# A change to a kernel

A Trainium2 kernel in raw Bass. Each change is traced through the code before it is run; then its result is given, and at the end why.

## The inputs

From the reference program:

~~~python
kernel_name = 'mk_adaln_d1_jaxref_r8_d3ca7a'
~~~

The reference program's inputs, by name, type and shape:

~~~text
L0_attn_x: float32 [4, 512, 128]
L0_attn_Wq: float32 [128, 128]
L0_attn_bq: float32 [128]
L0_attn_Wk: float32 [128, 128]
L0_attn_bk: float32 [128]
L0_attn_Wv: float32 [128, 128]
L0_attn_bv: float32 [128]
L0_ffn_gate_w: float32 [128, 8]
L0_ffn_gate_b: float32 [8]
L0_ffn_w1: float32 [8, 128, 256]
L0_ffn_b1: float32 [8, 256]
L0_ffn_w2: float32 [8, 128, 256]
L0_ffn_b2: float32 [8, 256]
L0_ffn_wg: float32 [8, 256, 256]
L0_ffn_bg: float32 [8, 256]
L0_ffn_w3: float32 [8, 256, 128]
L0_ffn_b3: float32 [8, 128]
L0_c: float32 [4, 128]
L0_wmod: float32 [128, 768]
~~~

## The kernel

This version passes the check below. Parts that the changes do not touch are left out, as marked.

~~~python
from contextlib import ExitStack
import concourse.bass as bass
from concourse import mybir
ALU = mybir.AluOpType
ACT = mybir.ActivationFunctionType
AX_X = mybir.AxisListType.X
F32 = mybir.dt.float32
F32R = mybir.dt.float32r
BF16 = mybir.dt.bfloat16
I32 = mybir.dt.int32
U32 = mybir.dt.uint32
P = 128
RING = 3
NEG = -1e30
EPS = 1e-5
def adaln_block(nc, x_in, wq_in, bq_in, wk_in, bk_in, wv_in, bv_in, gate_w_in, gate_b_in,
                w1_in, b1_in, w2_in, b2_in, wg_in, bg_in, w3_in, b3_in, c_in, wmod_in, out):
    B, T, D = x_in.shape
    E, _, F = w1_in.shape
    assert D == P and T % P == 0 and E == 8 and F == 2 * P
    J = T // P
    NB = B * J
    FC = F // P
    K2 = 2
    NR = NB * K2
    NT = (B * T * K2) // P + E - 1
    NT += -NT % RING
    NBIAS = 3 * F + D
    SCALE = 1.0 / float(D) ** 0.5
    SCORE_AT = [0, 512, 1024, 896]
    SCORES = 1280
    assert J == 4 and T == 512
    gate_rows = nc.dram_tensor("gate_rows", (B, 2, D), F32).ap()
    h2_rows = nc.dram_tensor("h2_rows", (B * T, D), F32).ap()
    y_rows = nc.dram_tensor("y_rows", (NR * P, D), F32).ap()
# ... lines 36 to 41 left out
    with ExitStack() as ctx:
        def sb(name, shape, dt=F32):
            return ctx.enter_context(nc.sbuf_tensor(name, shape, dt))
        def sem(name):
            return ctx.enter_context(nc.semaphore(name))
        psum = ctx.enter_context(nc.psum_tensor("psum", [P, 8, 512], F32))
        scores_ps = psum[:, 4:7, :].rearrange("p a n -> p (a n)")
        tiny = 320
# ... lines 50 to 52 left out
        before = sb("before", [P, P], BF16)
# ... lines 54 to 71 left out
        bqk = sb("bqk", [P, 2])
        bv_bc = sb("bv_bc", [P, P])
        gate_w = sb("gate_w", [P, E])
        gate_b = sb("gate_b", [P, E])
        raw = sb("raw", [P, NR * D])
        W12_HI, W12_LO, WG_HI, WG_LO = 0, 2 * F, 4 * F, (4 + FC) * F
        W3_AT = (4 + 2 * FC) * F
        BIAS_AT = W3_AT + FC * D
        REC = BIAS_AT + NBIAS
# ... lines 81 to 84 left out
        ga = sb("ga", [P, B, P])
# ... lines 86 to 88 left out
        mv = sb("mv", [P, 2, NB, 2])
        ln_v = sb("ln_v", [P, 2, NB])
        rs0 = sb("rs0", [P, 2, NB])
        newt_a = sb("newt_a", [P, 2, NB])
        newt_b = sb("newt_b", [P, 2, NB])
        rstd = sb("rstd", [P, 2, NB])
        nmr = sb("nmr", [P, 2, NB])
        norms = sb("norms", [P, 2, 2, J, P])
        xn, xn2 = norms[:, 0], norms[:, 1]
        ht = sb("ht", [P, T])
        ht_hi = sb("ht_hi", [P, T], F32R)
        ht_lo = sb("ht_lo", [P, T], F32R)
        qk_hi = sb("qk_hi", [P, 2, T], F32R)
        qk_lo = sb("qk_lo", [P, 2, T], F32R)
        v = sb("v", [P, 2, J, P])
        ex = sb("ex", [P, SCORES])
        mx = sb("mx", [P, 1])
        gmx = sb("gmx", [1, 1])
        nbias = sb("nbias", [P, 1])
        rowsum = sb("rowsum", [P, 1])
        rinv = sb("rinv", [P, 1])
        att = sb("att", [P, J, P])
        h2 = sb("h2", [P, 2, J, P])
        h2t = sb("h2t", [P, T])
        logits = sb("logits", [P, NB, E])
# ... lines 114 to 132 left out
        tile_f = sb("tile_f", [P, NR])
        lane_i = sb("lane_i", [P, NR], I32)
        lane_f = sb("lane_f", [P, NR])
        lane_hot = sb("lane_hot", [P, NR, P], BF16)
        tile_hot = ex[:, 0:NR * NT].rearrange("p (n t) -> p n t", t=NT)
        row_val = norms[:, :, :, :, :].rearrange("p a b j d -> p (a b j d)")[:, 0:NR * NT].bitcast(BF16) \
            .rearrange("p (n a t) -> p n a t", a=2, t=NT)
# ... lines 140 to 161 left out
        x_loaded = [sem(f"x_loaded{b}") for b in range(B)]
# ... lines 163 to 181 left out
        gates_loaded = sem("gates_loaded")
# ... lines 183 to 185 left out
        w_lo_ready = sem("w_lo_ready")
        var1_ready = sem("var1_ready")
        rs1_ready = sem("rs1_ready")
        norm1_step = sem("norm1_step")
        xn_ready = sem("xn_ready")
        xt_ps_ready = sem("xt_ps_ready")
        ht_ready = sem("ht_ready")
# ... lines 193 to 195 left out
        qk_hi_ready = sem("qk_hi_ready")
        qk_lo_ready = sem("qk_lo_ready")
        v_ps_ready = sem("v_ps_ready")
        v_ready = sem("v_ready")
        scores_ready = sem("scores_ready")
        mx_ready = sem("mx_ready")
        mx_t_ready = sem("mx_t_ready")
        gmx_ready = sem("gmx_ready")
        gmx_bc_ready = sem("gmx_bc_ready")
        nbias_ready = sem("nbias_ready")
        exp_done = sem("exp_done")
        pv_ready = sem("pv_ready")
        total_ready = sem("total_ready")
        rinv_ready = sem("rinv_ready")
        att_ready = sem("att_ready")
        x1_ready = sem("x1_ready")
        var2_ready = sem("var2_ready")
        rs2_ready = sem("rs2_ready")
        norm2_ready = sem("norm2_ready")
        xn2_ready = sem("xn2_ready")
        h2_ps_ready = sem("h2_ps_ready")
        h2_ready = sem("h2_ready")
        h2_stored = [sem(f"h2_stored{n}") for n in range(2)]
        x2t_ps_ready = sem("x2t_ps_ready")
        h2t_ready = sem("h2t_ready")
        logits_ps_ready = sem("logits_ps_ready")
        logits_ready = sem("logits_ready")
# ... lines 223 to 255 left out
        NCH = 4
        CH = E // NCH
        def weights(n):
            es = slice(n % NCH * CH, n % NCH * CH + CH)
            full = raw[:, :].rearrange("p (e n) -> p e n", e=E)[:, es]
            hi, lo = (W12_HI, W12_LO) if n < NCH else (WG_HI, WG_LO)
            return full, rec[:, es, hi:hi + 2 * F], rec[:, es, lo:lo + 2 * F]
# ... lines 263 to 315 left out
        def _(pool):
            steps = [0]
            def done(ins):
                steps[0] += 1
                ins.then_inc(const_step, 1)
                pool.wait_ge(const_step, steps[0])
# ... lines 322 to 339 left out
            nc.gpsimd.tensor_copy(kb_f[:], kb_i[:]).then_inc(iota_ready, 1)
            def weights_lo(n):
                pool.wait_ge(w12_loaded if n < NCH else wg_loaded, 32)
                pool.wait_ge(w_hi_ready, n + 1)
                full, hi, lo = weights(n)
                nc.gpsimd.tensor_tensor(lo, full, hi.bitcast(F32), ALU.subtract).then_inc(w_lo_ready, 1)
            rows = slice(J, NB)
            mv1, r0, na, nb_ = mv[:, 0, rows], rs0[:, 0, rows], newt_a[:, 0, rows], newt_b[:, 0, rows]
            step = nc.gpsimd
            pool.wait_ge(rs1_ready, 2)
            pool.wait_ge(var1_ready, 2)
            step.tensor_scalar(na, mv1[:, :, 1], EPS, None, ALU.add).then_inc(norm1_step, 1)
            pool.wait_ge(norm1_step, 1)
            step.tensor_tensor(nb_, na, r0, ALU.mult).then_inc(norm1_step, 1)
            pool.wait_ge(norm1_step, 2)
            step.tensor_tensor(na, nb_, r0, ALU.mult).then_inc(norm1_step, 1)
            pool.wait_ge(norm1_step, 3)
            step.tensor_scalar(nb_, na, -0.5, 1.5, ALU.mult, ALU.add).then_inc(norm1_step, 1)
            pool.wait_ge(norm1_step, 4)
            step.tensor_tensor(rstd[:, 0, rows], nb_, r0, ALU.mult).then_inc(norm1_step, 1)
            pool.wait_ge(norm1_step, 5)
            step.tensor_tensor(na, mv1[:, :, 0], rstd[:, 0, rows], ALU.mult).then_inc(norm1_step, 1)
            pool.wait_ge(norm1_step, 6)
            step.tensor_scalar(nmr[:, 0, rows], na, -1.0, None, ALU.mult).then_inc(norm1_step, 1)
            pool.wait_ge(norm1_step, 7)
            def normalise1(b):
                if b >= 2:
                    pool.wait_ge(xt_ps_ready, b - 1)
                for j in range(J):
                    n = b * J + j
                    ins = step.tensor_scalar(xn[:, b % 2, j], x[:, b, j], rstd[:, 0, n:n + 1], nmr[:, 0, n:n + 1],
                                             ALU.mult, ALU.add)
                ins.then_inc(xn_ready, 1)
            normalise1(1)
            normalise1(2)
            weights_lo(0)
            weights_lo(1)
            normalise1(3)
            for n in range(2, 2 * NCH):
                weights_lo(n)
            def gather(t):
                if t >= RING:
                    pool.wait_ge(m_xt_ps, t - RING + 1)
                nc.gpsimd.indirect_dma_start(
                    xg[:, t % RING], None, h2_rows,
                    bass.IndirectOffsetOnAxis(tok_i[:, t:t + 1].bitcast(U32), axis=0)).then_inc(gathered[t % RING], 16)
            def scatter(t):
                pool.wait_ge(m_y, t + 1)
                nc.gpsimd.indirect_dma_start(
                    y_rows, bass.IndirectOffsetOnAxis(row_i[:, t:t + 1].bitcast(U32), axis=0),
                    y[:, t % RING], None, bounds_check=NR * P - 1, oob_is_err=False).then_inc(scattered[t % RING], 16)
            pool.wait_ge(rows_idx_ready, 1)
            for n in range(2):
                pool.wait_ge(h2_stored[n], 16 * (B // 2))
            ahead = RING + 2
            for t in range(ahead):
# ... lines 396 to 401 left out
            def __init__(self, engine):
                self.engine = engine
                self.regs = [engine.alloc_register(f"rec_of_slot{r}") for r in range(RING)]
                self.held = {}
            def load(self, slot, t):
                self.engine.reg_load(self.regs[slot], te[0:1, bass.ds(t, 1)])
                self.held[slot] = self.engine.snap(self.regs[slot], min_val=0, max_val=(E - 1) * REC)
            def hold(self):
                for r in (2, 1, 0):
                    self.held[r] = self.engine.snap(self.regs[r], min_val=0, max_val=(E - 1) * REC)
            def cut(self, slot, at, n):
                return rec_all[:, bass.ds(self.held[slot] + at, n)]
        def pipeline(engine, step):
            last = NT // RING - 1
            step(-1, 1, True, True, False, False)
            step(-1, 2, True, True, True, False)
            for slot in range(RING):
                step(0, slot, True, True, True, True)
            with engine.Fori(1, last, 1) as turn:
                for slot in range(RING):
                    step(turn, slot, True, True, True, True)
            step(last, 0, True, False, True, True)
            step(last, 1, False, False, True, True)
            step(last, 2, False, False, False, True)
        @block.scalar
        def _(act):
            ac = nc.scalar.activation
            act.wait_ge(c_loaded, 16)
            ac(cs[:], c_sb[:], ACT.Silu).then_inc(silu_c_done, 1)
            nc.scalar.preload_act_table_set("natural_log_exp_and_others")
            lns = [0]
            def rsqrt_guess(layer, blocks, done):
                if lns[0] == 0:
                    act.wait_ge(consts_ready, 1)
                lns[0] += 1
                ac(ln_v[:, layer, blocks], mv[:, layer, blocks, 1], ACT.Ln, bias=eps_col[:, 0:1]).then_inc(act_step, 1)
                act.wait_ge(act_step, lns[0])
                ac(rs0[:, layer, blocks], ln_v[:, layer, blocks], ACT.Exp, scale=-0.5).then_inc(done, 1)
            def ht_take(b):
                act.wait_ge(xt_ps_ready, b + 1)
                if b == 0:
                    act.wait_ge(mod_ready, 1)
                else:
                    act.wait_ge(v_ps_ready, b)
                for h, done in ((ht_hi, ht_hi_ready), (ht, ht_ready)):
                    ac(h[:], psum[:, 0], ACT.Identity, bias=mod_t[:, 0, b:b + 1], scale=mod_t[:, 1, b:b + 1]) \
                        .then_inc(done, 1)
            def qk_round(b, n):
                act.wait_ge(qk_ps_ready, 2 * b + n + 1)
                if b == 0 and n == 0:
                    act.wait_ge(small_loaded, 80)
                if b >= 1 and n == 0:
                    act.wait_ge(scores_ready, b)
                ac(qk_hi[:, n], psum[:, 1 + n], ACT.Identity, bias=bqk[:, n:n + 1]).then_inc(qk_hi_ready, 1)
            def exps(b):
                act.wait_ge(nbias_ready, b + 1)
                if b >= 1:
                    act.wait_ge(total_ready, b)
                ac(ex[:], scores_ps[:, 0:SCORES], ACT.Exp, bias=nbias[:, 0:1], scale=SCALE,
                   accum_out=rowsum[:, 0:1]).then_inc(exp_done, 1)
            def weights_hi(n):
                act.wait_ge(w12_loaded if n < NCH else wg_loaded, 32)
                full, hi, _ = weights(n)
                ac(hi, full, ACT.Copy).then_inc(w_hi_ready, 1)
            def guess2(b):
                act.wait_ge(var2_ready, b + 1)
                rsqrt_guess(1, slice(b * J, b * J + J), rs2_ready)
            def normalise2(b):
                act.wait_ge(norm2_ready, b + 1)
                if b >= 2:
                    act.wait_ge(x2t_ps_ready, b - 1)
                for j in range(J):
                    n = b * J + j
                    ins = ac(xn2[:, b % 2, j], x[:, b, j], ACT.Identity, bias=nmr[:, 1, n:n + 1],
                             scale=rstd[:, 1, n:n + 1])
                ins.then_inc(xn2_ready, 1)
            def h2t_take(b):
                act.wait_ge(x2t_ps_ready, b + 1)
                ac(h2t[:], psum[:, 7], ACT.Identity, bias=mod_t[:, 2, b:b + 1], scale=mod_t[:, 3, b:b + 1]) \
                    .then_inc(h2t_ready, 1)
            def h2_take(b):
                act.wait_ge(h2_ps_ready, b + 1)
                if b >= 2:
                    act.wait_ge(h2_stored[b % 2], 16 * (b // 2))
                ac(h2[:, b % 2], psum[:, 0].rearrange("p (j d) -> p j d", j=J), ACT.Copy).then_inc(h2_ready, 1)
            act.wait_ge(var1_ready, 1)
            rsqrt_guess(0, slice(0, J), rs1_ready)
            act.wait_ge(var1_ready, 2)
            rsqrt_guess(0, slice(J, NB), rs1_ready)
            ht_take(0)
            qk_round(0, 0)
            qk_round(0, 1)
            weights_hi(0)
            weights_hi(1)
            for b in range(B):
                if b + 1 < B:
                    ht_take(b + 1)
                if b >= 1:
                    h2t_take(b - 1)
                if b + 1 < B:
                    qk_round(b + 1, 0)
                exps(b)
                if b + 1 < B:
                    qk_round(b + 1, 1)
                if b >= 1:
                    h2_take(b - 1)
                if b == 0:
                    weights_hi(2)
                    weights_hi(3)
                guess2(b)
                if b >= 2:
                    weights_hi(NCH + b - 2)
                normalise2(b)
            h2t_take(B - 1)
            h2_take(B - 1)
            weights_hi(NCH + 2)
            weights_hi(NCH + 3)
            act.wait_ge(gap_ready, 1)
            ac(gap_e[:], gap[:], ACT.Exp).then_inc(gap_e_ready, 1)
            nc.scalar.preload_act_table_set("silu_and_others")
            def xt_round(count):
                act.wait_ge(m_xt_ps, count)
                ac(xt_hi[:], psum[:, 0, 0:P], ACT.Copy).then_inc(m_xt_hi, 1)
            def step(turn, slot, up, nxt, mid, down):
                i = turn * RING + (slot + 2)
                if nxt:
                    xt_round(i + 2)
                if down:
                    act.wait_ge(m_st_ps, i - 1)
                    ac(st[:], psum[:, 4, 0:F], ACT.Copy).then_inc(m_st, 1)
                if up:
                    act.wait_ge(m_zt_ps, i + 1)
                    ac(zt_hi[:], psum[:, 2, 0:F], ACT.Copy).then_inc(m_zt_hi, 1)
                if mid:
                    act.wait_ge(m_gs, i)
                    ac(s[:], gs[:], ACT.Silu).then_inc(m_s, 1)
            xt_round(1)
            pipeline(act, step)
            for b in range(B):
                act.wait_ge(y_loaded[b], 16)
                for j in range(J):
                    n = b * J + j
# ... lines 544 to 546 left out
        def _(dve):
            vec = nc.vector
            steps = [0]
            def done(ins):
                steps[0] += 1
                ins.then_inc(dve_step, 1)
                dve.wait_ge(dve_step, steps[0])
            def over_j(t, b):
                return t[:, b].unsqueeze(1).to_broadcast([P, J, P])
            def variances(layer, blocks, done_sem):
                for n in blocks:
                    ins = vec.bn_stats(stats[:, layer, n], x[:, n // J, n % J])
                done(ins)
                for n in blocks:
                    ins = vec.bn_aggr(mv[:, layer, n], stats[:, layer, n])
                ins.then_inc(done_sem, 1)
            def refine(layer, b, rs_ready):
                ns = slice(b * J, b * J + J)
                r0, na, nb_ = rs0[:, layer, ns], newt_a[:, layer, ns], newt_b[:, layer, ns]
                dve.wait_ge(rs_ready, b + 1)
                done(vec.scalar_tensor_tensor(out=na, in0=mv[:, layer, ns, 1], scalar=EPS, in1=r0,
                                              op0=ALU.add, op1=ALU.mult))
                done(vec.scalar_tensor_tensor(out=nb_, in0=na, scalar=-0.5, in1=r0, op0=ALU.mult, op1=ALU.mult))
                done(vec.scalar_tensor_tensor(out=rstd[:, layer, ns], in0=nb_, scalar=1.5, in1=r0,
                                              op0=ALU.add, op1=ALU.mult))
                return vec.scalar_tensor_tensor(out=nmr[:, layer, ns], in0=mv[:, layer, ns, 0], scalar=-1.0,
                                                in1=rstd[:, layer, ns], op0=ALU.mult, op1=ALU.mult)
            def ht_rest(b):
                dve.wait_ge(ht_ready, b + 1)
                vec.tensor_tensor(ht_lo[:], ht[:], ht_hi[:].bitcast(F32), ALU.subtract).then_inc(ht_lo_ready, 1)
            def qkv_take(b):
                for n in range(2):
                    dve.wait_ge(qk_hi_ready, 2 * b + n + 1)
                    vec.scalar_tensor_tensor(out=qk_lo[:, n], in0=psum[:, 1 + n], scalar=bqk[:, n:n + 1],
                                             in1=qk_hi[:, n].bitcast(F32), op0=ALU.add, op1=ALU.subtract) \
                        .then_inc(qk_lo_ready, 1)
                dve.wait_ge(v_ps_ready, b + 1)
                if b >= 2:
                    dve.wait_ge(pv_ready, b - 1)
                vec.tensor_tensor(v[:, b % 2], psum[:, 3].rearrange("p (j d) -> p j d", j=J),
                                  bv_bc[:].unsqueeze(1).to_broadcast([P, J, P]), ALU.add).then_inc(v_ready, 1)
            def logits_take(b):
                dve.wait_ge(logits_ps_ready, b + 1)
                blocks = slice(b * J, b * J + J)
                vec.tensor_tensor(logits[:, blocks], psum[:, 1, 0:J * E].rearrange("p (j e) -> p j e", e=E),
                                  gate_b[:].unsqueeze(1).to_broadcast([P, J, E]), ALU.add).then_inc(logits_ready, 1)
                dve.wait_ge(logits_ready, b + 1)
                for n in range(b * J, b * J + J):
                    ins = vec.max(topv[:, n], logits[:, n])
                done(ins)
                for n in range(b * J, b * J + J):
                    ins = vec.max_index(topi[:, n], topv[:, n], logits[:, n])
                done(ins)
            dve.wait_ge(c_t_ps, 1)
            vec.tensor_copy(c_t[:], psum[:, 7, 0:B]).then_inc(c_t_ready, 1)
            dve.wait_ge(x_loaded[0], 16)
            variances(0, range(0, J), var1_ready)
            dve.wait_ge(var1_ready, 1)
            dve.wait_ge(mod_ps, 1)
            done(vec.tensor_copy(mod_t[:], psum[:, 3, 0:4 * B].rearrange("p (n b) -> p n b", b=B)))
# ... lines 607 to 611 left out
                ins = vec.tensor_scalar(xn[:, 0, j], x[:, 0, j], rstd[:, 0, j:j + 1], nmr[:, 0, j:j + 1],
                                        ALU.mult, ALU.add)
            ins.then_inc(xn_ready, 1)
            for b in range(1, B):
                dve.wait_ge(x_loaded[b], 16)
            variances(0, range(J, NB), var1_ready)
            dve.wait_ge(wqkv_loaded, 48)
            vec.tensor_copy(wqk_hi[:], wqk[:]).then_inc(wqk_hi_ready, 1)
            dve.wait_ge(wqk_hi_ready, 1)
            vec.tensor_tensor(wqk_lo[:], wqk[:], wqk_hi[:].bitcast(F32), ALU.subtract).then_inc(wqk_ready, 1)
            ht_rest(0)
            dve.wait_ge(gates_ps, 1)
# ... lines 624 to 628 left out
            vec.scalar_tensor_tensor(out=gates[:], in0=gate_sign[:], scalar=-1.0, in1=gates[:],
                                     op0=ALU.add, op1=ALU.mult).then_inc(gates_ready, 1)
            vec.memset(member[:, NB], 0.0)
            dve.wait_ge(small_loaded, 80)
            qkv_take(0)
            for b in range(B):
                dve.wait_ge(scores_ready, b + 1)
                vec.reduce_max(mx[:], scores_ps[:, 0:SCORES], AX_X).then_inc(mx_ready, 1)
                if b + 1 < B:
                    ht_rest(b + 1)
                dve.wait_ge(mx_t_ready, b + 1)
                vec.reduce_max(gmx[:], psum[0:1, 6, tiny:tiny + P], AX_X).then_inc(gmx_ready, 1)
                dve.wait_ge(gmx_bc_ready, b + 1)
                vec.tensor_scalar(nbias[:], psum[:, 6, tiny:tiny + 1], -SCALE, None, ALU.mult) \
                    .then_inc(nbias_ready, 1)
                if b + 1 < B:
                    qkv_take(b + 1)
                dve.wait_ge(total_ready, b + 1)
                vec.reciprocal(rinv[:], psum[:, 6, tiny:tiny + 1]).then_inc(rinv_ready, 1)
                dve.wait_ge(rinv_ready, b + 1)
                if b == 0:
                    dve.wait_ge(gates_loaded, 32)
                dve.wait_ge(pv_ready, b + 1)
                vec.scalar_tensor_tensor(out=att[:], in0=psum[:, 7].rearrange("p (j d) -> p j d", j=J),
                                         scalar=rinv[:, 0:1], in1=over_j(ga, b), op0=ALU.mult, op1=ALU.mult) \
                    .then_inc(att_ready, 1)
                dve.wait_ge(att_ready, b + 1)
                vec.tensor_tensor(x[:, b], att[:], x[:, b], ALU.add).then_inc(x1_ready, 1)
                dve.wait_ge(x1_ready, b + 1)
                variances(1, range(b * J, b * J + J), var2_ready)
                if b >= 1:
                    logits_take(b - 1)
                refine(1, b, rs2_ready).then_inc(norm2_ready, 1)
            logits_take(B - 1)
            done(vec.tensor_copy(topf[:], topi[:, :, 0:K2]))
            dve.wait_ge(iota_ready, 1)
            done(vec.tensor_tensor(chosen[:], iota_f[:, 0:E].unsqueeze(1).unsqueeze(1).to_broadcast([P, NB, K2, E]),
                                   topf[:].unsqueeze(3).to_broadcast([P, NB, K2, E]), ALU.is_equal))
            vec.tensor_tensor(member[:, 0:NB], chosen[:, :, 0], chosen[:, :, 1], ALU.add).then_inc(member_ready, 1)
            vec.tensor_tensor(gap[:], topv[:, :, 1], topv[:, :, 0], ALU.subtract).then_inc(gap_ready, 1)
            dve.wait_ge(ranks_ready, 1)
            ranks = psum[:, 7, 0:(NB + 1) * E].rearrange("p (n e) -> p n e", e=E)
# ... lines 671 to 685 left out
                                   tile_f[:].unsqueeze(2).to_broadcast([P, NR, NT]), ALU.is_equal))
            vec.tensor_scalar(row_val[:, :, 0], tile_hot, part_f[:, 0:1], None, ALU.mult)
            vec.tensor_tensor(row_val[:, :, 1], tile_hot, kb_f[:].unsqueeze(2).to_broadcast([P, NR, NT]), ALU.mult)
            for n in range(NR):
                ins = vec.tensor_scalar(lane_hot[:, n], iota_bf[:], lane_f[:, n:n + 1], None, ALU.is_equal)
            ins.then_inc(hot_ready, 1)
            done(vec.tensor_tensor(te_cmp, iota_f[0:1, 0:NT].unsqueeze(2).to_broadcast([1, NT, E]),
                                   tiles_to[0:1].unsqueeze(1).to_broadcast([1, NT, E]), ALU.is_ge))
            done(vec.tensor_reduce(te_f[:], te_cmp, AX_X, ALU.add))
            vec.tensor_scalar(te[:], te_f[:], float(E - 1), float(REC), ALU.min, ALU.mult).then_inc(te_ready, 1)
            dve.wait_ge(rows_ps_ready, 1)
            done(vec.tensor_copy(row_lo[:], psum[:, 6, 0:NT]))
# ... lines 698 to 708 left out
            def xt_rest(count):
                dve.wait_ge(m_xt_hi, count)
                vec.tensor_tensor(xt_lo[:], psum[:, 0, 0:P], xt_hi[:].bitcast(F32), ALU.subtract).then_inc(m_xt_lo, 1)
            def step(turn, slot, up, nxt, mid, down):
                i = turn * RING + (slot + 2)
                here, before_, before2 = (slot + 2) % RING, (slot + 1) % RING, slot
# ... lines 715 to 746 left out
            for b in range(B):
# ... lines 748 to 755 left out
                done(vec.tensor_tensor(att[:], att[:], over_j(gb, b), ALU.mult))
                vec.tensor_tensor(x[:, b], att[:], x[:, b], ALU.add).then_inc(out_ready, 1)
        @block.tensor
        def _(pe):
            mm = nc.tensor.matmul
            def split_product(acc, w_hi, w_lo, m_hi, m_lo, masked=False):
                mm(acc, w_hi, m_hi, start=True, stop=False)
                if masked:
                    mm(acc[:, 0:P], ident_bf[:], causal[:], start=False, stop=False, skip_group_check=True)
                mm(acc, w_hi, m_lo, start=False, stop=False)
                return mm(acc, w_lo, m_hi, start=False, stop=True)
# ... lines 767 to 776 left out
            ins.then_inc(gates_ps, 1)
            def turn_x(b):
                pe.wait_ge(xn_ready, b + 1)
                if b >= 3:
                    pe.wait_ge(h2_ready, b - 2)
                for j in range(J):
                    ins = nc.tensor.transpose(psum[:, 0, j * P:j * P + P], xn[:, b % 2, j], ident[:])
                ins.then_inc(xt_ps_ready, 1)
            def project_qk(b, n):
                if n == 0:
                    pe.wait_ge(ht_lo_ready, b + 1)
                    if b == 0:
                        pe.wait_ge(wqk_ready, 1)
                    else:
                        pe.wait_ge(qk_lo_ready, 2 * b)
                    if b >= 3:
                        pe.wait_ge(logits_ready, b - 2)
                split_product(psum[:, 1 + n], wqk_hi[:, n], wqk_lo[:, n], ht_hi[:], ht_lo[:]).then_inc(qk_ps_ready, 1)
            def project_v(b):
                if b == 0:
                    pe.wait_ge(mod_ready, 1)
                else:
                    pe.wait_ge(v_ready, b)
                for j in range(J):
                    ins = mm(psum[:, 3, j * P:j * P + P], ht[:, j * P:j * P + P], wv[:], start=True, stop=True)
                ins.then_inc(v_ps_ready, 1)
            def scores(b):
                pe.wait_ge(qk_lo_ready, 2 * b + 2)
                if b == 0:
                    pe.wait_ge(gates_ready, 1)
                else:
                    pe.wait_ge(exp_done, b)
                    pe.wait_ge(rinv_ready, b)
                for i in range(J):
                    n = T - i * P
                    acc = scores_ps[:, SCORE_AT[i]:SCORE_AT[i] + n]
                    ks, qs = slice(i * P, i * P + P), slice(i * P, T)
                    ins = split_product(acc, qk_hi[:, 1, ks], qk_lo[:, 1, ks], qk_hi[:, 0, qs], qk_lo[:, 0, qs],
                                        masked=True)
                ins.then_inc(scores_ready, 1)
            def turn_max(b):
                pe.wait_ge(mx_ready, b + 1)
                nc.tensor.transpose(psum[0:1, 6, tiny:tiny + P], mx[:], ident[:]).then_inc(mx_t_ready, 1)
            def spread_max(b):
                pe.wait_ge(gmx_ready, b + 1)
                mm(psum[:, 6, tiny:tiny + 1], ones[0:1, :], gmx[:], start=True, stop=True).then_inc(gmx_bc_ready, 1)
            def values(b):
                pe.wait_ge(exp_done, b + 1)
                mm(psum[:, 6, tiny:tiny + 1], ones[:], rowsum[:], start=True, stop=True).then_inc(total_ready, 1)
                pe.wait_ge(v_ready, b + 1)
                if b >= 1:
                    pe.wait_ge(h2t_ready, b)
                for j in range(J):
                    for i in range(j + 1):
                        at = SCORE_AT[i] + (j - i) * P
                        ins = mm(psum[:, 7, j * P:j * P + P], ex[:, at:at + P], v[:, b % 2, i],
                                 start=(i == 0), stop=(i == j))
                ins.then_inc(pv_ready, 1)
            def turn_x2(b):
                pe.wait_ge(xn2_ready, b + 1)
                for j in range(J):
                    ins = nc.tensor.transpose(psum[:, 7, j * P:j * P + P], xn2[:, b % 2, j], ident[:])
                ins.then_inc(x2t_ps_ready, 1)
            def gate(b):
                pe.wait_ge(h2t_ready, b + 1)
                pe.wait_ge(qk_lo_ready, 2 * min(b + 2, B - 1) + 1)
                if b >= 1:
                    pe.wait_ge(logits_ready, b)
                for j in range(J):
                    ins = mm(psum[:, 1, j * E:j * E + E], h2t[:, j * P:j * P + P], gate_w[:], start=True, stop=True)
                ins.then_inc(logits_ps_ready, 1)
            def turn_h2(b):
                pe.wait_ge(h2t_ready, b + 1)
                pe.wait_ge(ht_ready, min(b + 3, B))
                if b >= 1:
                    pe.wait_ge(h2_ready, b)
                for j in range(J):
                    ins = nc.tensor.transpose(psum[:, 0, j * P:j * P + P], h2t[:, j * P:j * P + P], ident[:])
                ins.then_inc(h2_ps_ready, 1)
            turn_x(0)
            project_qk(0, 0)
            project_qk(0, 1)
            project_v(0)
            for b in range(B):
                scores(b)
                if b + 1 < B:
                    turn_x(b + 1)
                if b >= 1:
                    turn_x2(b - 1)
                turn_max(b)
                if b + 1 < B:
                    project_qk(b + 1, 0)
                spread_max(b)
                if b + 1 < B:
                    project_qk(b + 1, 1)
                if b >= 1:
                    turn_h2(b - 1)
                if b + 1 < B:
                    project_v(b + 1)
                values(b)
                if b >= 1:
                    gate(b - 1)
            turn_x2(B - 1)
            gate(B - 1)
            turn_h2(B - 1)
            pe.wait_ge(member_ready, 1)
            pe.wait_ge(att_ready, B)
            ranks = psum[:, 7, 0:(NB + 1) * E]
            mm(ranks, before[:], member[:].rearrange("p n e -> p (n e)"), start=True, stop=False)
            for n in range(NB):
                mm(ranks[:, (n + 1) * E:], ones_bf[:],
                         member[:, n].unsqueeze(1).to_broadcast([P, NB - n, E]), start=False, stop=False,
                         skip_group_check=True)
            mm(ranks, ones_bf[:], member[:, NB].unsqueeze(1).to_broadcast([P, NB + 1, E]), start=False, stop=True).then_inc(ranks_ready, 1)
            pe.wait_ge(hot_ready, 1)
            for n in range(NR):
# ... lines 893 to 895 left out
            def turn_rows(slot, count, arrived):
                pe.wait_ge(gathered[slot], arrived)
                nc.tensor.transpose(psum[:, 0, 0:P], xg[:, slot], ident[:]).then_inc(m_xt_ps, 1)
            def step(turn, slot, up, nxt, mid, down):
                i = turn * RING + (slot + 2)
                here, before_, before2 = (slot + 2) % RING, (slot + 1) % RING, slot
# ... lines 902 to 949 left out
_INS = ['L0_attn_x', 'L0_attn_Wq', 'L0_attn_bq', 'L0_attn_Wk', 'L0_attn_bk', 'L0_attn_Wv', 'L0_attn_bv',
        'L0_ffn_gate_w', 'L0_ffn_gate_b', 'L0_ffn_w1', 'L0_ffn_b1', 'L0_ffn_w2', 'L0_ffn_b2', 'L0_ffn_wg',
        'L0_ffn_bg', 'L0_ffn_w3', 'L0_ffn_b3', 'L0_c', 'L0_wmod']
_OUTS = [((4, 512, 128), 'float32')]
def kernel(**inputs):
# ... lines 955 to 960 left out
    for name in _INS:
        a = _np.ascontiguousarray(inputs[name])
        arrays[f"in_{name}_dram"] = a
        args.append(nc.dram_tensor(f"in_{name}_dram", a.shape, _mybir.dt.from_np(a.dtype), kind="ExternalInput").ap())
    for i, (shape, dtype) in enumerate(_OUTS):
        dt = _mybir.dt.from_np(_np.dtype(dtype))
        args.append(nc.dram_tensor(f"out_{i}_dram", shape, dt, kind="ExternalOutput").ap())
# ... lines 968 to 972 left out
~~~

## The check

Each version is built for the chip and then run in the instruction-level simulator with its race detector on. The run must end, and the outputs must be finite and agree with the reference within bounds. A version can fail by a data race, a semaphore race, a deadlock, NaN or inf, wrong values, a read of memory that it has not written, or a refusal by the build. The simulator fills memory that was never written with NaN and refuses most reads of bytes that still belong to an earlier tile.

## Change 1, to the kernel above

~~~diff
--- before.py
+++ after.py
@@ -98,8 +98,8 @@
         ht = sb("ht", [P, T])
         ht_hi = sb("ht_hi", [P, T], F32R)
         ht_lo = sb("ht_lo", [P, T], F32R)
-        qk_hi = sb("qk_hi", [P, 2, T], F32R)
-        qk_lo = sb("qk_lo", [P, 2, T], F32R)
+        qk_hi = sb("qk_hi", [P, 2, 2, T], F32R)
+        qk_lo = sb("qk_lo", [P, 2, 2, T], F32R)
         v = sb("v", [P, 2, J, P])
         ex = sb("ex", [P, SCORES])
         mx = sb("mx", [P, 1])
@@ -133,7 +133,7 @@
         tile_f = sb("tile_f", [P, NR])
         lane_i = sb("lane_i", [P, NR], I32)
         lane_f = sb("lane_f", [P, NR])
-        lane_hot = sb("lane_hot", [P, NR, P], BF16)
+        lane_hot = raw[:, 0:NR * P // 2].bitcast(BF16).rearrange("p (n q) -> p n q", q=P)
         tile_hot = ex[:, 0:NR * NT].rearrange("p (n t) -> p n t", t=NT)
         row_val = norms[:, :, :, :, :].rearrange("p a b j d -> p (a b j d)")[:, 0:NR * NT].bitcast(BF16) \
             .rearrange("p (n a t) -> p n a t", a=2, t=NT)
@@ -343,25 +343,24 @@
                 pool.wait_ge(w_hi_ready, n + 1)
                 full, hi, lo = weights(n)
                 nc.gpsimd.tensor_tensor(lo, full, hi.bitcast(F32), ALU.subtract).then_inc(w_lo_ready, 1)
-            rows = slice(J, NB)
-            mv1, r0, na, nb_ = mv[:, 0, rows], rs0[:, 0, rows], newt_a[:, 0, rows], newt_b[:, 0, rows]
             step = nc.gpsimd
-            pool.wait_ge(rs1_ready, 2)
-            pool.wait_ge(var1_ready, 2)
-            step.tensor_scalar(na, mv1[:, :, 1], EPS, None, ALU.add).then_inc(norm1_step, 1)
-            pool.wait_ge(norm1_step, 1)
-            step.tensor_tensor(nb_, na, r0, ALU.mult).then_inc(norm1_step, 1)
-            pool.wait_ge(norm1_step, 2)
-            step.tensor_tensor(na, nb_, r0, ALU.mult).then_inc(norm1_step, 1)
-            pool.wait_ge(norm1_step, 3)
-            step.tensor_scalar(nb_, na, -0.5, 1.5, ALU.mult, ALU.add).then_inc(norm1_step, 1)
-            pool.wait_ge(norm1_step, 4)
-            step.tensor_tensor(rstd[:, 0, rows], nb_, r0, ALU.mult).then_inc(norm1_step, 1)
-            pool.wait_ge(norm1_step, 5)
-            step.tensor_tensor(na, mv1[:, :, 0], rstd[:, 0, rows], ALU.mult).then_inc(norm1_step, 1)
-            pool.wait_ge(norm1_step, 6)
-            step.tensor_scalar(nmr[:, 0, rows], na, -1.0, None, ALU.mult).then_inc(norm1_step, 1)
-            pool.wait_ge(norm1_step, 7)
+            counts = [0]
+            def refine1(first, last, ready):
+                rows = slice(first * J, last * J)
+                mv1, r0, na, nb_ = mv[:, 0, rows], rs0[:, 0, rows], newt_a[:, 0, rows], newt_b[:, 0, rows]
+                def then(ins):
+                    counts[0] += 1
+                    ins.then_inc(norm1_step, 1)
+                    pool.wait_ge(norm1_step, counts[0])
+                pool.wait_ge(var1_ready, ready)
+                pool.wait_ge(rs1_ready, ready)
+                then(step.tensor_scalar(na, mv1[:, :, 1], EPS, None, ALU.add))
+                then(step.tensor_tensor(nb_, na, r0, ALU.mult))
+                then(step.tensor_tensor(na, nb_, r0, ALU.mult))
+                then(step.tensor_scalar(nb_, na, -0.5, 1.5, ALU.mult, ALU.add))
+                then(step.tensor_tensor(rstd[:, 0, rows], nb_, r0, ALU.mult))
+                then(step.tensor_tensor(na, mv1[:, :, 0], rstd[:, 0, rows], ALU.mult))
+                then(step.tensor_scalar(nmr[:, 0, rows], na, -1.0, None, ALU.mult))
             def normalise1(b):
                 if b >= 2:
                     pool.wait_ge(xt_ps_ready, b - 1)
@@ -370,12 +369,12 @@
                     ins = step.tensor_scalar(xn[:, b % 2, j], x[:, b, j], rstd[:, 0, n:n + 1], nmr[:, 0, n:n + 1],
                                              ALU.mult, ALU.add)
                 ins.then_inc(xn_ready, 1)
+            refine1(1, 2, 2)
             normalise1(1)
+            refine1(2, B, 3)
             normalise1(2)
-            weights_lo(0)
-            weights_lo(1)
             normalise1(3)
-            for n in range(2, 2 * NCH):
+            for n in range(2 * NCH):
                 weights_lo(n)
             def gather(t):
                 if t >= RING:
@@ -450,9 +449,9 @@
                 act.wait_ge(qk_ps_ready, 2 * b + n + 1)
                 if b == 0 and n == 0:
                     act.wait_ge(small_loaded, 80)
-                if b >= 1 and n == 0:
-                    act.wait_ge(scores_ready, b)
-                ac(qk_hi[:, n], psum[:, 1 + n], ACT.Identity, bias=bqk[:, n:n + 1]).then_inc(qk_hi_ready, 1)
+                if b >= 2 and n == 0:
+                    act.wait_ge(scores_ready, b - 1)
+                ac(qk_hi[:, b % 2, n], psum[:, 1 + n], ACT.Identity, bias=bqk[:, n:n + 1]).then_inc(qk_hi_ready, 1)
             def exps(b):
                 act.wait_ge(nbias_ready, b + 1)
                 if b >= 1:
@@ -484,38 +483,38 @@
                 if b >= 2:
                     act.wait_ge(h2_stored[b % 2], 16 * (b // 2))
                 ac(h2[:, b % 2], psum[:, 0].rearrange("p (j d) -> p j d", j=J), ACT.Copy).then_inc(h2_ready, 1)
-            act.wait_ge(var1_ready, 1)
-            rsqrt_guess(0, slice(0, J), rs1_ready)
-            act.wait_ge(var1_ready, 2)
-            rsqrt_guess(0, slice(J, NB), rs1_ready)
+            def guess1(first, last, ready):
+                act.wait_ge(var1_ready, ready)
+                rsqrt_guess(0, slice(first * J, last * J), rs1_ready)
+            guess1(0, 1, 1)
+            guess1(1, 2, 2)
             ht_take(0)
+            guess1(2, B, 3)
             qk_round(0, 0)
             qk_round(0, 1)
-            weights_hi(0)
-            weights_hi(1)
-            for b in range(B):
-                if b + 1 < B:
-                    ht_take(b + 1)
-                if b >= 1:
-                    h2t_take(b - 1)
-                if b + 1 < B:
-                    qk_round(b + 1, 0)
-                exps(b)
-                if b + 1 < B:
-                    qk_round(b + 1, 1)
-                if b >= 1:
-                    h2_take(b - 1)
+            ht_take(1)
+            for b in range(B + 2):
+                if 1 <= b <= B:
+                    guess2(b - 1)
+                if b + 2 < B:
+                    ht_take(b + 2)
+                if b >= 2:
+                    h2t_take(b - 2)
                 if b == 0:
-                    weights_hi(2)
-                    weights_hi(3)
-                guess2(b)
+                    qk_round(1, 0)
+                    qk_round(1, 1)
+                if b < B:
+                    exps(b)
+                if b + 2 < B:
+                    qk_round(b + 2, 0)
+                    qk_round(b + 2, 1)
+                if 1 <= b <= B:
+                    normalise2(b - 1)
                 if b >= 2:
-                    weights_hi(NCH + b - 2)
-                normalise2(b)
-            h2t_take(B - 1)
-            h2_take(B - 1)
-            weights_hi(NCH + 2)
-            weights_hi(NCH + 3)
+                    h2_take(b - 2)
+                if b < NCH:
+                    weights_hi(2 * b)
+                    weights_hi(2 * b + 1)
             act.wait_ge(gap_ready, 1)
             ac(gap_e[:], gap[:], ACT.Exp).then_inc(gap_e_ready, 1)
             nc.scalar.preload_act_table_set("silu_and_others")
@@ -574,12 +573,13 @@
             def ht_rest(b):
                 dve.wait_ge(ht_ready, b + 1)
                 vec.tensor_tensor(ht_lo[:], ht[:], ht_hi[:].bitcast(F32), ALU.subtract).then_inc(ht_lo_ready, 1)
-            def qkv_take(b):
+            def qk_rest(b):
                 for n in range(2):
                     dve.wait_ge(qk_hi_ready, 2 * b + n + 1)
-                    vec.scalar_tensor_tensor(out=qk_lo[:, n], in0=psum[:, 1 + n], scalar=bqk[:, n:n + 1],
-                                             in1=qk_hi[:, n].bitcast(F32), op0=ALU.add, op1=ALU.subtract) \
+                    vec.scalar_tensor_tensor(out=qk_lo[:, b % 2, n], in0=psum[:, 1 + n], scalar=bqk[:, n:n + 1],
+                                             in1=qk_hi[:, b % 2, n].bitcast(F32), op0=ALU.add, op1=ALU.subtract) \
                         .then_inc(qk_lo_ready, 1)
+            def v_take(b):
                 dve.wait_ge(v_ps_ready, b + 1)
                 if b >= 2:
                     dve.wait_ge(pv_ready, b - 1)
@@ -588,7 +588,7 @@
             def logits_take(b):
                 dve.wait_ge(logits_ps_ready, b + 1)
                 blocks = slice(b * J, b * J + J)
-                vec.tensor_tensor(logits[:, blocks], psum[:, 1, 0:J * E].rearrange("p (j e) -> p j e", e=E),
+                vec.tensor_tensor(logits[:, blocks], psum[:, 7, 0:J * E].rearrange("p (j e) -> p j e", e=E),
                                   gate_b[:].unsqueeze(1).to_broadcast([P, J, E]), ALU.add).then_inc(logits_ready, 1)
                 dve.wait_ge(logits_ready, b + 1)
                 for n in range(b * J, b * J + J):
@@ -612,9 +612,8 @@
                 ins = vec.tensor_scalar(xn[:, 0, j], x[:, 0, j], rstd[:, 0, j:j + 1], nmr[:, 0, j:j + 1],
                                         ALU.mult, ALU.add)
             ins.then_inc(xn_ready, 1)
-            for b in range(1, B):
-                dve.wait_ge(x_loaded[b], 16)
-            variances(0, range(J, NB), var1_ready)
+            dve.wait_ge(x_loaded[1], 16)
+            variances(0, range(J, 2 * J), var1_ready)
             dve.wait_ge(wqkv_loaded, 48)
             vec.tensor_copy(wqk_hi[:], wqk[:]).then_inc(wqk_hi_ready, 1)
             dve.wait_ge(wqk_hi_ready, 1)
@@ -629,37 +628,50 @@
             vec.scalar_tensor_tensor(out=gates[:], in0=gate_sign[:], scalar=-1.0, in1=gates[:],
                                      op0=ALU.add, op1=ALU.mult).then_inc(gates_ready, 1)
             vec.memset(member[:, NB], 0.0)
+            for b in range(2, B):
+                dve.wait_ge(x_loaded[b], 16)
+            variances(0, range(2 * J, NB), var1_ready)
             dve.wait_ge(small_loaded, 80)
-            qkv_take(0)
-            for b in range(B):
-                dve.wait_ge(scores_ready, b + 1)
-                vec.reduce_max(mx[:], scores_ps[:, 0:SCORES], AX_X).then_inc(mx_ready, 1)
-                if b + 1 < B:
-                    ht_rest(b + 1)
-                dve.wait_ge(mx_t_ready, b + 1)
-                vec.reduce_max(gmx[:], psum[0:1, 6, tiny:tiny + P], AX_X).then_inc(gmx_ready, 1)
-                dve.wait_ge(gmx_bc_ready, b + 1)
-                vec.tensor_scalar(nbias[:], psum[:, 6, tiny:tiny + 1], -SCALE, None, ALU.mult) \
-                    .then_inc(nbias_ready, 1)
-                if b + 1 < B:
-                    qkv_take(b + 1)
-                dve.wait_ge(total_ready, b + 1)
-                vec.reciprocal(rinv[:], psum[:, 6, tiny:tiny + 1]).then_inc(rinv_ready, 1)
-                dve.wait_ge(rinv_ready, b + 1)
+            qk_rest(0)
+            v_take(0)
+            ht_rest(1)
+            for b in range(B + 2):
+                if b < B:
+                    dve.wait_ge(scores_ready, b + 1)
+                    vec.reduce_max(mx[:], scores_ps[:, 0:SCORES], AX_X).then_inc(mx_ready, 1)
+                if 1 <= b <= B:
+                    refine(1, b - 1, rs2_ready).then_inc(norm2_ready, 1)
+                if b < B:
+                    dve.wait_ge(mx_t_ready, b + 1)
+                    vec.reduce_max(gmx[:], psum[0:1, 6, tiny:tiny + P], AX_X).then_inc(gmx_ready, 1)
+                    dve.wait_ge(gmx_bc_ready, b + 1)
+                    vec.tensor_scalar(nbias[:], psum[:, 6, tiny:tiny + 1], -SCALE, None, ALU.mult) \
+                        .then_inc(nbias_ready, 1)
                 if b == 0:
-                    dve.wait_ge(gates_loaded, 32)
-                dve.wait_ge(pv_ready, b + 1)
-                vec.scalar_tensor_tensor(out=att[:], in0=psum[:, 7].rearrange("p (j d) -> p j d", j=J),
-                                         scalar=rinv[:, 0:1], in1=over_j(ga, b), op0=ALU.mult, op1=ALU.mult) \
-                    .then_inc(att_ready, 1)
-                dve.wait_ge(att_ready, b + 1)
-                vec.tensor_tensor(x[:, b], att[:], x[:, b], ALU.add).then_inc(x1_ready, 1)
-                dve.wait_ge(x1_ready, b + 1)
-                variances(1, range(b * J, b * J + J), var2_ready)
-                if b >= 1:
-                    logits_take(b - 1)
-                refine(1, b, rs2_ready).then_inc(norm2_ready, 1)
-            logits_take(B - 1)
+                    qk_rest(1)
+                    v_take(1)
+                if b + 2 < B:
+                    ht_rest(b + 2)
+                if 2 <= b < B + 2:
+                    logits_take(b - 2)
+                if b + 2 < B:
+                    qk_rest(b + 2)
+                if b < B:
+                    dve.wait_ge(total_ready, b + 1)
+                    vec.reciprocal(rinv[:], psum[:, 6, tiny:tiny + 1]).then_inc(rinv_ready, 1)
+                    dve.wait_ge(rinv_ready, b + 1)
+                    if b == 0:
+                        dve.wait_ge(gates_loaded, 32)
+                    dve.wait_ge(pv_ready, b + 1)
+                    vec.scalar_tensor_tensor(out=att[:], in0=psum[:, 7].rearrange("p (j d) -> p j d", j=J),
+                                             scalar=rinv[:, 0:1], in1=over_j(ga, b), op0=ALU.mult, op1=ALU.mult) \
+                        .then_inc(att_ready, 1)
+                    dve.wait_ge(att_ready, b + 1)
+                    vec.tensor_tensor(x[:, b], att[:], x[:, b], ALU.add).then_inc(x1_ready, 1)
+                    dve.wait_ge(x1_ready, b + 1)
+                    variances(1, range(b * J, b * J + J), var2_ready)
+                if b + 2 < B:
+                    v_take(b + 2)
             done(vec.tensor_copy(topf[:], topi[:, :, 0:K2]))
             dve.wait_ge(iota_ready, 1)
             done(vec.tensor_tensor(chosen[:], iota_f[:, 0:E].unsqueeze(1).unsqueeze(1).to_broadcast([P, NB, K2, E]),
@@ -686,6 +698,7 @@
                                    tile_f[:].unsqueeze(2).to_broadcast([P, NR, NT]), ALU.is_equal))
             vec.tensor_scalar(row_val[:, :, 0], tile_hot, part_f[:, 0:1], None, ALU.mult)
             vec.tensor_tensor(row_val[:, :, 1], tile_hot, kb_f[:].unsqueeze(2).to_broadcast([P, NR, NT]), ALU.mult)
+            dve.wait_ge(w_lo_ready, 2 * NCH)
             for n in range(NR):
                 ins = vec.tensor_scalar(lane_hot[:, n], iota_bf[:], lane_f[:, n:n + 1], None, ALU.is_equal)
             ins.then_inc(hot_ready, 1)
@@ -789,8 +802,6 @@
                         pe.wait_ge(wqk_ready, 1)
                     else:
                         pe.wait_ge(qk_lo_ready, 2 * b)
-                    if b >= 3:
-                        pe.wait_ge(logits_ready, b - 2)
                 split_product(psum[:, 1 + n], wqk_hi[:, n], wqk_lo[:, n], ht_hi[:], ht_lo[:]).then_inc(qk_ps_ready, 1)
             def project_v(b):
                 if b == 0:
@@ -811,7 +822,8 @@
                     n = T - i * P
                     acc = scores_ps[:, SCORE_AT[i]:SCORE_AT[i] + n]
                     ks, qs = slice(i * P, i * P + P), slice(i * P, T)
-                    ins = split_product(acc, qk_hi[:, 1, ks], qk_lo[:, 1, ks], qk_hi[:, 0, qs], qk_lo[:, 0, qs],
+                    hi, lo = qk_hi[:, b % 2], qk_lo[:, b % 2]
+                    ins = split_product(acc, hi[:, 1, ks], lo[:, 1, ks], hi[:, 0, qs], lo[:, 0, qs],
                                         masked=True)
                 ins.then_inc(scores_ready, 1)
             def turn_max(b):
@@ -825,7 +837,9 @@
                 mm(psum[:, 6, tiny:tiny + 1], ones[:], rowsum[:], start=True, stop=True).then_inc(total_ready, 1)
                 pe.wait_ge(v_ready, b + 1)
                 if b >= 1:
-                    pe.wait_ge(h2t_ready, b)
+                    pe.wait_ge(att_ready, b)
+                if b >= 2:
+                    pe.wait_ge(logits_ready, b - 1)
                 for j in range(J):
                     for i in range(j + 1):
                         at = SCORE_AT[i] + (j - i) * P
@@ -834,20 +848,20 @@
                 ins.then_inc(pv_ready, 1)
             def turn_x2(b):
                 pe.wait_ge(xn2_ready, b + 1)
+                pe.wait_ge(att_ready, min(b + 2, B))
+                if b >= 1:
+                    pe.wait_ge(logits_ready, b)
                 for j in range(J):
                     ins = nc.tensor.transpose(psum[:, 7, j * P:j * P + P], xn2[:, b % 2, j], ident[:])
                 ins.then_inc(x2t_ps_ready, 1)
             def gate(b):
                 pe.wait_ge(h2t_ready, b + 1)
-                pe.wait_ge(qk_lo_ready, 2 * min(b + 2, B - 1) + 1)
-                if b >= 1:
-                    pe.wait_ge(logits_ready, b)
                 for j in range(J):
-                    ins = mm(psum[:, 1, j * E:j * E + E], h2t[:, j * P:j * P + P], gate_w[:], start=True, stop=True)
+                    ins = mm(psum[:, 7, j * E:j * E + E], h2t[:, j * P:j * P + P], gate_w[:], start=True, stop=True)
                 ins.then_inc(logits_ps_ready, 1)
             def turn_h2(b):
                 pe.wait_ge(h2t_ready, b + 1)
-                pe.wait_ge(ht_ready, min(b + 3, B))
+                pe.wait_ge(ht_ready, min(b + 5, B))
                 if b >= 1:
                     pe.wait_ge(h2_ready, b)
                 for j in range(J):
@@ -857,28 +871,31 @@
             project_qk(0, 0)
             project_qk(0, 1)
             project_v(0)
-            for b in range(B):
-                scores(b)
-                if b + 1 < B:
-                    turn_x(b + 1)
-                if b >= 1:
-                    turn_x2(b - 1)
-                turn_max(b)
-                if b + 1 < B:
-                    project_qk(b + 1, 0)
-                spread_max(b)
-                if b + 1 < B:
-                    project_qk(b + 1, 1)
-                if b >= 1:
-                    turn_h2(b - 1)
-                if b + 1 < B:
-                    project_v(b + 1)
-                values(b)
-                if b >= 1:
-                    gate(b - 1)
-            turn_x2(B - 1)
-            gate(B - 1)
-            turn_h2(B - 1)
+            turn_x(1)
+            for b in range(B + 2):
+                if b < B:
+                    scores(b)
+                if b == 0:
+                    project_qk(1, 0)
+                    project_qk(1, 1)
+                    project_v(1)
+                if b + 2 < B:
+                    turn_x(b + 2)
+                if b >= 2:
+                    turn_x2(b - 2)
+                if b < B:
+                    turn_max(b)
+                    spread_max(b)
+                if b >= 2:
+                    gate(b - 2)
+                if b + 2 < B:
+                    project_qk(b + 2, 0)
+                    project_qk(b + 2, 1)
+                    project_v(b + 2)
+                if b < B:
+                    values(b)
+                if b >= 2:
+                    turn_h2(b - 2)
             pe.wait_ge(member_ready, 1)
             pe.wait_ge(att_ready, B)
             ranks = psum[:, 7, 0:(NB + 1) * E]
~~~

### Trace

1. The diff, hunk by hunk.
- `qk_hi`, `qk_lo`: shape becomes `[P, 2, 2, T]`, a batch-parity axis added.
- `lane_hot`: its own buffer becomes a BF16 view of `raw[:, 0:2048]`.
- Pool: `refine1(first, last, ready)` in two groups, counted on `norm1_step`; `weights_lo` moved after all `normalise1`.
- ACT: `guess1` in three groups; `qk_round` uses slot `b % 2` and waits `scores_ready, b - 1` from b = 2; main loop runs to `B + 2`.
- DVE: `qkv_take` split into `qk_rest` and `v_take`; logits read from bank 7; variances of layer 0 in three groups; loop to `B + 2`; new `w_lo_ready` wait before `lane_hot`.
- PE: `project_qk` loses its `logits_ready` wait; `scores` uses parity; `values` and `turn_x2` gain `att_ready`/`logits_ready` waits; `gate` moves to bank 7; `turn_h2` waits `ht_ready, min(b + 5, B)`; new program order.

2. Space. B = 4, T = 512, NR = 32. Each of `qk_hi` and `qk_lo` grows by 2·512·4 = 4096 bytes a partition, 8192 in all. `lane_hot` gave back 32·128·2 = 8192 bytes. The net is zero. The view spans 2048 of the 4096 fp32 columns of `raw`, so it is in bounds. Its writers follow `dve.wait_ge(w_lo_ready, 2 * NCH)`, and each `weights_lo(n)` waits `w_hi_ready, n + 1`, so both readers of `raw` are done by then.

3. Layer-0 statistics. Does each group wait for its own rows? `var1_ready` gets 1 for blocks 0-3, 2 for 4-7, 3 for 8-15. ACT `guess1(1, 2, 2)` and `guess1(2, B, 3)` match, and `rs1_ready` reaches 2 and 3. Pool `refine1(1, 2, 2)` and `refine1(2, B, 3)` wait on both. `then` makes `norm1_step` run 1..7, then 8..14, waiting after each, so Pool's cross-core caveat in the Trainium skill's "GPSIMD Engine Reference" (consecutive Pool instructions are not a barrier) is met. Part of batch 0's DVE refinement is left out (lines 607 to 611) and unchanged.

4. Early bank 0. PE now issues `turn_x(1)` straight after `project_v(0)`. Could it overwrite bank 0 under `ht_take(0)`? `project_qk(0, 0)` waited `ht_lo_ready, 1`; DVE's `ht_rest(0)` waited `ht_ready, 1`, the second ACT read of bank 0. Closed. `turn_x(2)` follows `project_qk(1, 0)`, which waited `ht_lo_ready, 2`; same argument for `ht_take(1)`.

5. `ht` reuse. `ht_take(1)` waits `v_ps_ready, 1`, whose matmuls come after `project_qk(0, *)`. The Trainium skill's "TensorE: Matmul & The Clock Gate" states matmuls complete in program order, so reads of `ht`, `ht_hi` and `ht_lo` are over. `ht_rest(1)` waits `ht_ready, 2` and inherits this.

6. Run b = 0. PE: `scores(0)` waits `qk_lo_ready, 2` and `gates_ready`; then `project_qk(1, 0)` waits `ht_lo_ready, 2`, given by DVE's `ht_rest(1)` before its loop. `project_v(1)` waits `v_ready, 1`, given by `v_take(0)`. `turn_x(2)` waits `xn_ready, 3`; Pool's `normalise1(2)` waits only `xt_ps_ready, 1`. So `xt_ps_ready` becomes 3.
ACT at b = 0: `ht_take(2)` waits `xt_ps_ready, 3` and `v_ps_ready, 2`, both met; `qk_round(1, 0)` and `(1, 1)` wait `qk_ps_ready` 3 and 4; `exps(0)` waits `nbias_ready, 1`.
DVE: `reduce_max`, `mx_t_ready, 1`, `gmx`, `nbias`, then `qk_rest(1)`, `v_take(1)`, `ht_rest(2)`.
PE: `project_qk(2, 0)` waits `ht_lo_ready, 3` and `qk_lo_ready, 4`, both reachable. ACT `qk_round(2, 0)` waits `scores_ready, 1`. DVE `qk_rest(2)` then passes, `values(0)` gives `total_ready` and `pv_ready`, and `x1_ready`, `var2_ready` follow. The first trip completes.

7. Run b = 1 on PE. `scores(1)` waits `qk_lo_ready, 4`, `exp_done, 1`, `rinv_ready, 1`: all met. Next `b + 2 < B` calls `turn_x(3)`. The function itself is outside every hunk and still holds `if b >= 3: pe.wait_ge(h2_ready, b - 2)`, that is `h2_ready >= 1`. Who gives the first increment? The printed incrementer is ACT's `h2_take(0)`: `.then_inc(h2_ready, 1)`, after `act.wait_ge(h2_ps_ready, b + 1)`. `h2_ps_ready` comes from PE's `turn_h2(0)`.

8. Where is `turn_h2(0)`? In the new loop it is `if b >= 2: turn_h2(b - 2)`, so it stands at the end of trip b = 2. `turn_x(3)` stands in trip b = 1, earlier on the same PE stream. In the old loop `turn_h2(0)` was in trip 1 and `turn_x(3)` in trip 2, which made the wait satisfiable. Now PE waits at `turn_x(3)` for a count that PE itself can cause only later.

9. Can anything else break the cycle? `turn_h2(0)` additionally waits `ht_ready, min(5, 4)` = 4, and `ht_ready` 4 needs `ht_take(3)`, which waits `xt_ps_ready, 4` from `turn_x(3)`. This shows that the new order intends `turn_h2` after `turn_x(3)`, contrary to the kept wait. ACT at b = 1 does `guess2(0)`, then stops at `ht_take(3)`. DVE at b = 1 does `reduce_max`, `refine(1, 0)`, then stops at `mx_t_ready, 2`, since `turn_max(1)` is behind `turn_x(3)`. ACT's `h2_take(0)` is at b = 2, also behind `ht_take(3)`. The wait is a certain deadlock on every schedule. The left-out ranges could only matter by raising `h2_ready` elsewhere; no printed line does so.

10. Remaining places before the stop, for a race met sooner. Slot reuse of `qk_hi[:, 0]` by `qk_round(2, 0)`: closed by `scores_ready, 1`; `qk_lo[:, 0]` by `qk_rest(2)` inherits it through `qk_hi_ready`. `project_qk(2)` overwriting banks 1 and 2: `qk_lo_ready, 4` covers ACT's and DVE's reads. `v_take(2)` into `v[:, 0]`: `pv_ready, 1`. Bank 3: `v_ready, b`. `scores(1)` over banks 4-6: `exp_done, 1` and `rinv_ready, 1`, the latter after `gmx` and `nbias` reads. None of these is open.

11. Bank 7 in later trips: `turn_x2(0)` waits `att_ready, 2`, `gate(0)` waits `h2t_ready, 1`, `values(2)` waits `logits_ready, 1`. These look ordered but are never reached.

12. Weighing: no earlier race or build refusal is visible, and the wait `h2_ready >= 1` in `turn_x(3)` cannot be met. The forecast is a deadlock with PE at `turn_x(3)`, ACT at `ht_take(3)` and DVE at `mx_t_ready, 2`.

Verdict before the run: it deadlocks (chance of passing: 3 in 100).

### Result

The version deadlocked.

~~~text
DeadlockException: Deadlock detected!
simulate(): machine quiescent with 26 timeline(s) still parked — deadlock:
  core 0 I-1667: parked on SemWait { wait: SyncWait { sync_type: semaphore, id: 160, ant_name: Some("h2_ready"), wait_mode: sem_ge_imm, wait_value: Some(1), wait_reg: None }, receive_overhead_ns: 29 }
  core 0 I-188: parked on SemWait { wait: SyncWait { sync_type: semaphore, id: 128, ant_name: Some("w_hi_ready"), wait_mode: sem_ge_imm, wait_value: Some(3), wait_reg: None }, receive_overhead_ns: 35 }
  core 0 I-571: parked on SemWait { wait: SyncWait { sync_type: semaphore, id: 134, ant_name: Some("xt_ps_ready"), wait_mode: sem_ge_imm, wait_value: Some(4), wait_reg: None }, receive_overhead_ns: 4 }
  core 0 I-80: parked on SemWait { wait: SyncWait { sync_type: semaphore, id: 128, ant_name: Some("w_hi_ready"), wait_mode: sem_ge_imm, wait_value: Some(4), wait_reg: None }, receive_overhead_ns: 0 }
[cut]
~~~

## Trying a fix

Steps 7 to 9 found this fault: `h2_ready`, `wait_value: Some(1)`, at I-1667 is PE's wait in `turn_x(3)`; `xt_ps_ready`, `Some(4)`, at I-571 fits `ht_take(3)` behind it. The new order leaves no `turn_h2` ahead of any `turn_x`, so the stale wait must go.

~~~diff
--- before.py
+++ after.py
@@ -791,6 +791,4 @@
             def turn_x(b):
                 pe.wait_ge(xn_ready, b + 1)
-                if b >= 3:
-                    pe.wait_ge(h2_ready, b - 2)
                 for j in range(J):
                     ins = nc.tensor.transpose(psum[:, 0, j * P:j * P + P], xn[:, b % 2, j], ident[:])
~~~

`turn_x(3)` still follows `project_qk(2, 0)`, whose `ht_lo_ready` 3 covers both ACT reads of bank 0. `turn_h2(0)` waits for `ht_ready` 4, so its data enters the bank afterwards. Traced to `b = 5`, the waits on banks 0 and 7 are reachable and ordered. The patch takes no space. The remaining risk is a hidden fault in left-out loads or stores, or in the later life of `raw` under `lane_hot`; a pass is likely. Chance of passing: 87 in 100.

The patched version passed the check.

The pass confirms that the kept wait was the fault and that the order without it completes within bounds; the patched version was not run on a chip. The patch cures the fault: PE no longer waits for its own later work, and bank 0 keeps its order through `ht_lo_ready` and `ht_ready`. It gives up no part of the change and no overlap. Moving `turn_h2(0)` earlier would not serve alone, since it waits for `ht_ready` at 4.

## Why change 1 failed

A semaphore wait on an in-order stream cannot be met by that stream's later work. The rule follows from the code; the Trainium skill's "Debugging Trainium Hangs" lists unsatisfiable waits as a cause of hangs, so a chip would hang too (not run).

Before the change, `turn_h2(0)` stood a trip ahead of `turn_x(3)`, and the deleted wait kept `turn_x(3)` from overwriting bank 0 before `h2_take(0)` had read it.

The trace in hindsight. Steps 7 to 9 decided it and hold: the kept wait, the place of `turn_h2(0)` in trip 2, and the ACT stop at `ht_take(3)`. In step 6 Pool's wait on `xt_ps_ready` at 1 is met by `turn_x(0)`, so `turn_x(2)` runs. The doubt in step 9 about left-out lines raising `h2_ready` is settled: the count never reached 1. Step 11's bank 7 order, only sketched, was not reached in the failing run; the patched version carries the same lines and passes.

To carry over. When a loop on an in-order engine is re-pipelined so that a call moves a trip earlier, check the waits inside the called function that the diff leaves alone, and find whether their increments depend on work that now stands later on the same engine.
